# A change to a kernel

A Trainium2 kernel in raw Bass. Each change is traced through the code before it is run; then its result is given, and at the end why.

## The inputs

From the reference program:

~~~python
kernel_name = 'mk_seq_postln_d2_jaxref_r8_927d2f'
~~~

The reference program's inputs, by name, type and shape:

~~~text
L0_attn_x: float32 [4, 512, 256]
L0_attn_wq: float32 [256, 2048]
L0_attn_w_down: float32 [256, 128]
L0_attn_w_up: float32 [128, 4096]
L0_attn_wo: float32 [2048, 256]
L0_ffn_W_router: float32 [256, 8]
L0_ffn_W_gate: float32 [256, 688]
L0_ffn_W_up: float32 [256, 688]
L0_ffn_W_down: float32 [688, 256]
L0_ffn_sA_gate: float32 [256, 8]
L0_ffn_sB_gate: float32 [8, 688]
L0_ffn_sA_up: float32 [256, 8]
L0_ffn_sB_up: float32 [8, 688]
L0_ffn_sA_down: float32 [688, 8]
L0_ffn_sB_down: float32 [8, 256]
L0_ffn_A_gate: float32 [8, 256, 8]
L0_ffn_B_gate: float32 [8, 8, 688]
L0_ffn_A_up: float32 [8, 256, 8]
L0_ffn_B_up: float32 [8, 8, 688]
L0_ffn_A_down: float32 [8, 688, 8]
L0_ffn_B_down: float32 [8, 8, 256]
L0_ffn_expert_bias: float32 [8]
L1_attn_Wq: float32 [256, 2048]
L1_attn_Wk: float32 [256, 2048]
L1_attn_Wv: float32 [256, 2048]
L1_attn_Wo: float32 [2048, 256]
L1_attn_bo: float32 [256]
L1_ffn_gate_w: float32 [64, 256]
L1_ffn_w_gate: float32 [64, 256, 176]
L1_ffn_w_up: float32 [64, 256, 176]
L1_ffn_w_down: float32 [64, 176, 256]
L1_ffn_sw_gate: float32 [256, 352]
L1_ffn_sw_up: float32 [256, 352]
L1_ffn_sw_down: float32 [352, 256]
~~~

## The kernel

This version passes the check below. Parts that the changes do not touch are left out, as marked.

~~~python
from contextlib import ExitStack
import numpy as np
import concourse.bass as bass
from concourse import mybir
ALU = mybir.AluOpType
ACT = mybir.ActivationFunctionType
AX_X = mybir.AxisListType.X
F32 = mybir.dt.float32
F32R = mybir.dt.float32r
BF16 = mybir.dt.bfloat16
U32 = mybir.dt.uint32
P = 128
BATCH, T, D = 4, 512, 256
# ... lines 14 to 43 left out
def program(nc, io, out):
    ctx = ExitStack()
    with ctx:
# ... lines 47 to 51 left out
        ps = ctx.enter_context(nc.psum_tensor("ps", [P, 8, 512], F32))
        BS, BA, BW, BO = 0, 2, 4, 7
# ... lines 54 to 88 left out
        pT = place("pT", 164, [P, TPB - 1, T], F32R)
# ... lines 90 to 220 left out
        ptlo_ready = sem("ptlo_ready")
        transposed, pt_copied, pv_done, ot_copied = sem("transposed"), sem("pt_copied"), sem("pv_done"), sem("ot_copied")
# ... lines 223 to 631 left out
        def _(act):
            def copy(o, i):
                return nc.scalar.activation(o, i, ACT.Copy)
            def split_wq(g):
                act.wait_ge(wq_loaded, 16 * g + 16)
                nc.scalar.activation(wq[0][:], wq_in[:], ACT.Copy, scale=SCALE).then_inc(wq_hi, 1)
            def split_wk(g):
                act.wait_ge(wk_loaded, 16 * g + 16)
                copy(wk[0][:], wk_in[:]).then_inc(wk_hi, 1)
            def x_halves(b):
                for k in range(KD):
                    act.wait_ge(x_turned, 2 * b + k + 1)
                    copy(xT[0][:, k, b * T:(b + 1) * T], ps[:, 2 * b + k, :]).then_inc(xhi_ready, 1)
            def c_halves(b):
                act.wait_ge(c_ready, b + 1)
                copy(cT[0][:, b * T:(b + 1) * T], ps[:, b, :]).then_inc(chi_ready, 1)
            nc.scalar.dma_start(wd_in[:], io["L0_attn_w_down"].rearrange("(k p) n -> p k n", p=P)).then_inc(wd_loaded, 16)
            act.wait_ge(consts_ready, 5)
            copy(identr[:], ident[:]).then_inc(consts_ready, 1)
            x_halves(0)
            act.wait_ge(wd_loaded, 16)
            copy(wd[0][:], wd_in[:]).then_inc(wd_hi, 1)
            x_halves(1)
            x_halves(2)
            c_halves(0)
            x_halves(3)
            for b in range(1, BATCH):
                c_halves(b)
            split_wq(0)
            split_wk(0)
            for b in range(BATCH):
                act.wait_ge(c_turned, b + 1)
                copy(c_tok[0][:, b, :, :], ps[:, 4 + b, 0:(TPB - 1) * P].rearrange("p (i l) -> p i l", i=TPB - 1))
                copy(c_end[:, b, :], ps[:, 4 + b, (TPB - 1) * P:T]).then_inc(ctok_ready, 1)
            for j in range(4):
                act.wait_ge(wv_turned, j + 1)
                copy(wvT[:, 4 * j:4 * j + 4, :], ps[:, (0, 1, 4, 5)[j], :].rearrange("p (i l) -> p i l", i=4)).then_inc(wvT_ready, 1)
            for j in range(8):
                act.wait_ge(u_ready, j + 1)
                copy(U[:, 2 * j:2 * j + 2, :], ps[:, (6, 7, 0, 1, 4, 5, 6, 7)[j], :].rearrange("p (i l) -> p i l", i=2)).then_inc(u_copied, 1)
            def ffn_weights_halves(n):
                if n == 4:
                    act.wait_ge(gu_loaded, 32)
                    act.wait_ge(proj_ready, PROJECTIONS)
                if n == 5:
                    act.wait_ge(la_loaded, 8 * 16)
                if n == 6:
                    act.wait_ge(lb_loaded, 64)
                for m in w0_hi_at[n]:
                    halves, whole = w0_pieces[m]
                    copy(halves[0], whole).then_inc(w0_hi, 1)
            def x1_halves(b):
                for k in range(KD):
                    act.wait_ge(x1_turned, b * KD + (k + 1))
                    copy(x1T[b % 2][0][:, k, :], ps[:, x1_bank(b) + k, :]).then_inc(x1hi_ready, 1)
            def step(g, n, first, last):
                s = g * STEPS + n
                start = first and n == 0
                hh = n % 2
                def exps(i):
                    act.wait_ge(negmax_ready, 4 * s + i + 1)
                    if not (first and n < 2) and i == 0:
                        act.wait_ge(transposed, 3 * s - 3)
                    off = P * (i * (i + 1) // 2)
                    nc.scalar.activation(probs[hh][:, off:off + (i + 1) * P], ps[:, BS + i % 2, 0:(i + 1) * P], ACT.Exp,
                                         bias=nm[:, hh, i:i + 1], scale=-1.0,
                                         accum_out=rs[:, hh, i:i + 1]).then_inc(probs_ready, 1)
                exps(0)
                exps(1)
                if not start:
                    act.wait_ge(pv_done, s)
                    copy(oT[:], ps[:, BO, :]).then_inc(ot_copied, 1)
                exps(2)
                exps(3)
                if n == 3 and not last:
                    act.wait_ge(proj_ready, s + LOOK)
                    split_wq(g + 1)
                if n == 4 and not last:
                    act.wait_ge(proj_ready, s + LOOK)
                    split_wk(g + 1)
                act.wait_ge(transposed, 3 * s + 1)
                if not start:
                    act.wait_ge(pv_done, s)
                copy(pT[:, 0, 0:2 * P], ps[:, BW + 2, 0:2 * P])
                copy(pT[:, 1, P:2 * P], ps[:, BW + 2, 2 * P:3 * P]).then_inc(pt_copied, 1)
# ... lines 717 to 723 stand in the diff
                if last and n in w0_hi_at:
                    ffn_weights_halves(n)
            def pair(g, first, last):
                for n in range(STEPS):
                    step(g, n, first, last)
            pair(0, True, False)
            with act.Fori(1, PAIRS - 1) as g:
                pair(g, False, False)
            pair(PAIRS - 1, False, True)
            def scores0(b):
                act.wait_ge(logits_ready, b + 1)
                bank = logits_bank(b)
                nc.scalar.activation(sig[:].rearrange("p (k i) e -> p k i e", k=2),
                                     ps[:, bank:bank + 2, 0:2 * NA].rearrange("p k (i c) -> p k i c", i=2)[:, :, :, 0:E0],
                                     ACT.Sigmoid).then_inc(sig_ready, 1)
            def xa_halves(b):
                for w in range(2):
                    act.wait_ge(xa_turned, b * 2 + (w + 1))
                    copy(xaT[0][:, w, :], ps[0:NL, xa_bank(b) + w, :]).then_inc(xahi_ready, 1)
            def x2_halves(b, bank):
                for k in range(KD):
                    act.wait_ge(x2_turned, b * KD + (k + 1))
                    copy(x2T[b][0][:, k, :], ps[:, bank + k, :]).then_inc(x2Thi_ready, 1)
            def x2_rows(b):
                act.wait_ge(x2_ready, b * TPB + TPB)
                t = bass.ds(b * TPB, TPB)
                copy(x2[0][:, t, 0:D - 1], acc[:, t, 0:D - 1]).then_inc(x2hi_ready, 1)
            def ffn0(b, last):
                for m, (f, size) in enumerate(F0S):
                    act.wait_ge(gate_ready, b * FT0 + (m + 1))
                    if m >= 2:
                        act.wait_ge(hid_ready, b * FT0 + (m - 1))
                    nc.scalar.activation(gated[m % 2][0:size, :], ps[0:size, m % 2, :], ACT.Silu).then_inc(gated_ready, 1)
                    if m == 4 and not last:
                        x1_halves(b + 1)
                    if m == 3 and last:
                        x2_halves(0, 4)
                if not last:
                    scores0(b + 1)
                    xa_halves(b + 1)
                else:
                    x2_halves(1, 4)
                    x2_halves(2, 4)
                act.wait_ge(ha_turned, b + 1)
                copy(haT[:], ps[0:NL, 6, :]).then_inc(haT_ready, 1)
                if not last:
                    x2_rows(b)
            scores0(0)
            act.wait_ge(pv_done, STEPS * PAIRS)
            copy(oT[:], ps[:, BO, :]).then_inc(ot_copied, 1)
            xa_halves(0)
            for b in range(BATCH):
                ffn0(b, b == BATCH - 1)
            def relu(o, i):
                return nc.scalar.activation(o, i, ACT.Relu)
            def keys(n, p, bank=1):
                act.wait_ge(k_ready, 4 * n + (p + 1))
                if p == 0 and not (isinstance(n, int) and n == 0):
                    act.wait_ge(g_ready, 2 * n)
                relu(k3[0][:, p, :], ps[:, bank, :]).then_inc(khi_ready, 1)
            def grams(n, half):
                for k in (1, 0):
                    act.wait_ge(g_ready, 2 * n + (2 - k))
                    if k == 1 and not (isinstance(n, int) and n == 0):
                        act.wait_ge(kv_ready, n)
                        act.wait_ge(ksb_ready, 16 * n)
                    copy(g3[:, k, :], ps[:, 2 + k, :]).then_inc(g_copied, 1)
                    if k == 1:
                        act.wait_ge(g_copied, 2 * n + 1)
                        nc.scalar.dma_start(ks_dram[half:half + 1, :], g3[P - 1:P, 1, :]).then_inc(ks_stored, 16)
            def turned(u):
                act.wait_ge(qt_ready, u + 1)
                if not (isinstance(u, int) and u == 0):
                    act.wait_ge(out3_ready, u)
                copy(qn3[0][:], ps[:, 4, :].rearrange("p (j t) -> p j t", j=PPC)).then_inc(qnhi_ready, 1)
            def x3_halves(b):
                for k in range(KD):
                    act.wait_ge(x3_turned, b * KD + (k + 1))
                    copy(x3T[b][0][:, k, :], ps[:, x3_bank(b, k), :]).then_inc(x3hi_ready, 1)
            def chunk3(c, first, last):
                for b in range(BATCH):
                    n = c * BATCH + b
                    for i in range(TPB):
# ... lines 807 to 816 left out
                        if i == 0:
# ... lines 818 to 820 left out
                            for h in range(2):
                                r = slice(64 * h, 64 * h + 64)
                                copy(kvT[0][r, :, r], ps[r, 2, :].rearrange("p (j e) -> p j e", j=PPC)[:, :, r]).then_inc(kvhi_ready, 1)
                        if i == 1:
                            for k in range(2):
# ... lines 826 to 828 left out
                                copy(kvo[0][:, 2 * k:2 * k + 2, :], ps[:, 3 + 2 * k, :].rearrange("p (j n) -> p j n", j=2)
# ... lines 830 to 836 left out
                        if i == 3 and last and b == 2:
                            act.wait_ge(sw_loaded, 5 * 16)
                            act.wait_ge(gw_turned, 1)
                            copy(gwT[0][:], ps[:, 5, 0:KD * E1].rearrange("p (k e) -> p k e", k=KD)).then_inc(sw_hi, 1)
                            act.wait_ge(q_ready, (BLOCKS - 1) * TPB)
                            copy(sw[0][:], sw_in[:]).then_inc(sw_hi, 1)
# ... lines 843 to 874 left out
            def shared_rows(b, h):
# ... lines 876 to 878 left out
                copy(o, ps[:, shared_bank(b, h), :].rearrange("p (i n) -> p i n", i=2)).then_inc(shared_done, 1)
# ... lines 880 to 899 left out
            def turned_rows(s):
# ... lines 901 to 903 left out
                copy(xsT[s % 2][:], ps[:, 0, 0:KD * P].rearrange("p (k n) -> p k n", k=KD)).then_inc(xsT_ready, 1)
# ... lines 905 to 922 left out
            for s in range(GROUPS):
                act.wait_ge(hE_turned, s + 1)
                copy(hET[:], ps[0:IH, 0, 0:2 * P].rearrange("p (k n) -> p k n", k=2)).then_inc(hET_ready, 1)
# ... lines 926 to 946 left out
        def _(dve):
            def rest(o, whole, hi):
                return nc.vector.tensor_tensor(o, whole, hi.bitcast(F32), ALU.subtract)
            def split_wq(g):
                dve.wait_ge(wq_hi, g + 1)
                nc.vector.scalar_tensor_tensor(out=wq[1][:], in0=wq_in[:], scalar=SCALE, in1=wq[0][:].bitcast(F32),
                                               op0=ALU.mult, op1=ALU.subtract).then_inc(wq_lo, 1)
            def split_wk(g):
                dve.wait_ge(wk_hi, g + 1)
                rest(wk[1][:], wk_in[:], wk[0][:]).then_inc(wk_lo, 1)
            def products(idx, parity, early):
                dve.wait_ge(proj_ready, idx + 1)
                if not early:
                    dve.wait_ge(roped, 4 * idx - 4)
                for w in range(2):
                    nc.vector.tensor_tensor(prod[parity][w][:], ps[:, BA:BA + 2, :],
                                            rope[:, w:w + 1, :].broadcast_to([P, 2, T]), ALU.mult).then_inc(products_ready, 1)
            def x_rests(b):
                for k in range(KD):
                    dve.wait_ge(xhi_ready, 2 * b + k + 1)
                    rest(xT[1][:, k, b * T:(b + 1) * T], ps[:, 2 * b + k, :],
                         xT[0][:, k, b * T:(b + 1) * T]).then_inc(xlo_ready, 1)
            def c_rests(b):
                dve.wait_ge(chi_ready, b + 1)
                rest(cT[1][:, b * T:(b + 1) * T], ps[:, b, :], cT[0][:, b * T:(b + 1) * T]).then_inc(clo_ready, 1)
            x_rests(0)
            dve.wait_ge(wd_hi, 1)
            rest(wd[1][:], wd_in[:], wd[0][:]).then_inc(wd_lo, 1)
            x_rests(1)
            x_rests(2)
            c_rests(0)
            x_rests(3)
            for b in range(1, BATCH):
                c_rests(b)
            split_wq(0)
            split_wk(0)
            for b in range(BATCH):
                dve.wait_ge(ctok_ready, b + 1)
                rest(c_tok[1][:, b, :, :], ps[:, 4 + b, 0:(TPB - 1) * P].rearrange("p (i l) -> p i l", i=TPB - 1),
                     c_tok[0][:, b, :, :]).then_inc(clo_ready, 1)
            dve.wait_ge(rope_loaded, 16)
            dve.wait_ge(consts_ready, 5)
            for idx in range(LOOK - 1):
                products(idx, idx % 2, idx < 2)
            done = [0, 0]
            def link(ins):
                done[1] += 1
                return ins.then_inc(dchain, 1)
            def settle():
                dve.wait_ge(dchain, done[0] + done[1])
            def settle_by_memset():
                settle()
                nc.vector.memset(scratch[:], 0.0)
            def tiles(b):
                return [acc[:, bass.ds(b * TPB + i, 1), :] for i in range(TPB)]
            def statistics(tiles, n):
                nc.vector.memset(scratch[:], 0.0)
                for i, a in enumerate(tiles):
                    link(nc.vector.bn_stats(stat[:, i, :], a))
                settle_by_memset()
                for i in range(len(tiles)):
                    link(nc.vector.bn_aggr(meanvar[:, i, :], stat[:, i, :]))
                settle()
                nc.vector.tensor_scalar(vareps[:], meanvar[:, :, 1], EPS, None, ALU.add).then_inc(var_ready, 1)
                if n is not None:
                    dve.wait_ge(rstd_ready, n)
            def step(g, n, first, last):
                s = g * STEPS + n
                hh = n % 2
                def top(i):
                    dve.wait_ge(scores_ready, 4 * s + i + 1)
                    dve.sem_inc(scores_seen, 1)
                    row = ps[:, BS + i % 2, 0:(i + 1) * P]
                    nc.vector.tensor_tensor_reduce(out=row, in0=row, in1=causal[:, T - (i + 1) * P:T], scale=-1.0, scalar=-MASKED,
                                                   op0=ALU.add, op1=ALU.min, accum_out=nm[:, hh, i:i + 1]).then_inc(negmax_ready, 1)
                top(0)
                top(1)
                if n <= STEPS - LOOK or not last:
                    products(s + (LOOK - 1), (n + 1) % 2, False)
                top(2)
                top(3)
                if not (first and n == 0):
# ... lines 1029 to 1039 stand in the diff
                    split_wq(g + 1)
                if n == 4 and not last:
                    split_wk(g + 1)
                if last:
                    if n == 2:
                        dve.wait_ge(acc_added, 4 * s)
                        statistics(tiles(0), None)
                    if n == 3:
                        dve.wait_ge(rstd_ready, 1)
                        for i, a in enumerate(tiles(0)):
                            nc.vector.tensor_scalar(a, a, meanvar[:, i, 0:1], rstd[:, i:i + 1],
                                                    ALU.subtract, ALU.mult).then_inc(x1_ready, 1)
                    if n == 6:
                        x1_rests(0)
                    if n in w0_lo_at:
                        for m in w0_lo_at[n]:
                            halves, whole = w0_pieces[m]
                            dve.wait_ge(w0_hi, w0_first + m + 1)
                            rest(halves[1], whole, halves[0]).then_inc(w0_lo, 1)
            def x1_rests(b):
                for k in range(KD):
                    dve.wait_ge(x1hi_ready, b * KD + (k + 1))
                    rest(x1T[b % 2][1][:, k, :], ps[:, x1_bank(b) + k, :], x1T[b % 2][0][:, k, :]).then_inc(x1lo_ready, 1)
            def add(s, n):
                b, hh = n // 2, n % 2
                dve.wait_ge(rinv_ready, s + 1)
                for i in range(TPB):
                    dve.wait_ge(out_ready, 2 * s + i // 2 + 1)
                    if i == 0 and (not isinstance(s, int) or s > 0):
                        dve.wait_ge(acc_added, 4 * s)
                    a = acc[:, b * TPB + i, :]
                    nc.vector.scalar_tensor_tensor(out=a, in0=ps[:, BW + i // 2, (i % 2) * D:(i % 2 + 1) * D],
                                                   scalar=rinv[:, hh, i:i + 1], in1=a,
                                                   op0=ALU.mult, op1=ALU.add).then_inc(acc_added, 1)
            def pair(g, first, last):
                for n in range(STEPS):
                    step(g, n, first, last)
            pair(0, True, False)
            with dve.Fori(1, PAIRS - 1) as g:
                pair(g, False, False)
            pair(PAIRS - 1, False, True)
            def norm1(b):
                statistics(tiles(b), 2 * b)
                dve.wait_ge(x1_turned, 2 * b)
                for i, a in enumerate(tiles(b)):
                    nc.vector.tensor_scalar(x1s[:, i, :], a, meanvar[:, i, 0:1], rstd[:, i:i + 1],
                                            ALU.subtract, ALU.mult).then_inc(x1_ready, 1)
                for i, a in enumerate(tiles(b)):
                    link(nc.vector.tensor_scalar(a, a, meanvar[:, i, 0:1], rstd[:, i:i + 1], ALU.subtract, ALU.mult))
            def route0(b):
                bank = logits_bank(b)
                dve.wait_ge(sig_ready, b + 1)
                link(nc.vector.tensor_tensor(biased[:], sig[:], ebias[:].rearrange("p (a e) -> p a e", a=1).broadcast_to([P, TPB, E0]),
                                             ALU.add))
                settle_by_memset()
                for i in range(TPB):
                    link(nc.vector.max(top8[:, i, :], biased[:, i, :]))
                settle_by_memset()
                for i in range(TPB):
                    link(nc.vector.max_index(topi[:, i, :], top8[:, i, :], biased[:, i, :]))
                settle()
                link(nc.vector.tensor_copy(topf[:], topi[:]))
                settle()
                for n, o in enumerate((one0, one1)):
                    link(nc.vector.tensor_tensor(o[:], iota8[:, 0:E0].rearrange("p (a e) -> p a e", a=1).broadcast_to([P, TPB, E0]),
                                                 topf[:, :, n:n + 1].broadcast_to([P, TPB, E0]), ALU.is_equal))
                settle()
                link(nc.vector.tensor_tensor(one0[:], one0[:], one1[:], ALU.add))
                settle()
                link(nc.vector.tensor_tensor(picked[:], one0[:], sig[:], ALU.mult))
                settle()
                link(nc.vector.tensor_reduce(den[:], picked[:], AX_X, ALU.add))
                settle()
                link(nc.vector.tensor_scalar(den[:], den[:], 1e-8, float(R0), ALU.add, ALU.mult))
                settle()
                link(nc.vector.reciprocal(den[:], den[:]))
                settle()
                link(nc.vector.tensor_tensor(wnext[:, :, 1:1 + E0], picked[:],
                                             den[:].rearrange("p (i a) -> p i a", a=1).broadcast_to([P, TPB, E0]), ALU.mult))
                settle()
# ... lines 1120 to 1491 left out
                add_sums(b)
                statistics16(b, fin, lambda: last_shift(b - 1))
            last_tiles()
        @block.tensor
        def _(pe):
            def mm3(o, lhs, rhs, start, stop):
                for j, (a, c) in enumerate(HALVES):
                    last = pe.matmul(o, lhs(a), rhs(c), start=start and j == 0, stop=stop and j == 2)
                return last
            def turn_x(b):
                pe.wait_ge(x_in[b], 16)
                for k in range(KD):
                    for i in range(TPB):
                        last = pe.transpose(ps[:, 2 * b + k, i * P:(i + 1) * P],
                                            acc[:, b * TPB + i, k * P:(k + 1) * P], ident[:])
                    last.then_inc(x_turned, 1)
            def latent(b):
                pe.wait_ge(xlo_ready, 2 * b + 2)
                for k in range(KD):
                    last = mm3(ps[:, b, :], lambda a: wd[a][:, k, :],
                               lambda c: xT[c][:, k, b * T:(b + 1) * T], k == 0, k == KD - 1)
                last.then_inc(c_ready, 1)
            pe.wait_ge(consts_ready, 5)
            for _ in range(12):
                pe.transpose(ps[:, 7, 0:P], ident[:], ident[:])
            turn_x(0)
            turn_x(1)
            turn_x(2)
            pe.wait_ge(wd_lo, 1)
            latent(0)
            turn_x(3)
            for b in range(1, BATCH):
                latent(b)
            for b in range(BATCH):
                if b == 0:
                    pe.wait_ge(consts_ready, 6)
                pe.wait_ge(clo_ready, b + 1)
                for i in range(TPB):
                    t0 = b * T + i * P
                    for h in range(2):
                        last = pe.matmul(ps[:, 4 + b, i * P:(i + 1) * P], cT[h][:, t0:t0 + P], identr[:],
                                         start=h == 0, stop=h == 1)
                last.then_inc(c_turned, 1)
            def project(which, b, idx, g):
                if not (isinstance(idx, int) and idx == 0):
                    pe.wait_ge(products_ready, 2 * idx)
                pe.wait_ge(wq_lo if which == 0 else wk_lo, g + 1)
                t = slice(b * T, (b + 1) * T)
                for half in range(2):
                    o = ps[:, BA + half, :]
                    if which == 0:
                        for k in range(KD):
                            last = mm3(o, lambda a: wq[a][:, k, half:2 * DH:2], lambda c: xT[c][:, k, t], k == 0, k == KD - 1)
                    else:
                        last = mm3(o, lambda a: wk[a][:, half:2 * DH:2], lambda c: cT[c][:, t], True, True)
                last.then_inc(proj_ready, 1)
            def turn_wv():
                pe.wait_ge(wvo_loaded, 32)
                for j in range(4):
                    if j == 2:
                        pe.wait_ge(ctok_ready, 4)
                        pe.wait_ge(clo_ready, BATCH + 4)
                    for i in range(4):
                        last = pe.transpose(ps[:, (0, 1, 4, 5)[j], i * P:(i + 1) * P], wv[:, 4 * j + i, :], ident[:])
                    last.then_inc(wv_turned, 1)
            def multiply_wv_wo(j):
                pe.wait_ge(wvT_ready, max(j // 2 + 1, (1, 1, 1, 2, 3, 4, 1, 1)[j]))
                if j >= 6:
                    pe.wait_ge(u_copied, j - 5)
                for i in range(2):
                    last = pe.matmul(ps[:, (6, 7, 0, 1, 4, 5, 6, 7)[j], i * D:(i + 1) * D], wvT[:, 2 * j + i, :],
                                     wo[:, 2 * j + i, :], start=True, stop=True)
                last.then_inc(u_ready, 1)
            project(0, 0, 0, 0)
            turn_wv()
            multiply_wv_wo(0)
            for idx in range(1, LOOK):
                project(idx % 2, idx // 2, idx, 0)
                for j in range(3 * idx - 2, min(3 * idx + 1, 8)):
                    multiply_wv_wo(j)
# ... lines 1572 to 1584 stand in the diff
                    last = pe.matmul(ps[:, BO, k * P:T], c_tok[0][:, b, k, :], pT_low[:, k, k * P:T],
                                     start=False, stop=k == TPB - 2)
                last.then_inc(pv_done, 1)
            def project_out(s, g, n):
                pe.wait_ge(ot_copied, s + 1)
                for i in range(TPB):
                    last = pe.matmul(ps[:, BW + i // 2, (i % 2) * D:(i % 2 + 1) * D], oT[:, i * P:(i + 1) * P],
                                     U[:, bass.ds(2 * g + n % 2, 1), :], start=True, stop=True)
                    if i % 2:
                        last.then_inc(out_ready, 1)
            def turn_x1(b):
                pe.wait_ge(x1_ready, b * TPB + TPB)
                if b:
                    pe.wait_ge(xalo_ready, b * 2)
                rows_in = x1s if b else acc
                for k in range(KD):
                    for i in range(TPB):
                        last = pe.transpose(ps[:, x1_bank(b) + k, i * P:(i + 1) * P], rows_in[:, i, k * P:(k + 1) * P], ident[:])
                    last.then_inc(x1_turned, 1)
            def step(g, n, first, last_pair):
                s = g * STEPS + n
                b, hh = n // 2, n % 2
                before = (s - 1, g if n else g - 1, (n - 1) % STEPS)
                def scores(i):
                    if not (first and n == 0 and i < 2):
                        pe.wait_ge(probs_ready, 4 * s + i - 1)
                    bank = BS + i % 2
                    pe.matmul(ps[:, bank, 0:(i + 1) * P], qT[:, hh, b, i * P:(i + 1) * P], kT[:, hh, b, 0:(i + 1) * P],
                              start=True, stop=True).then_inc(scores_ready, 1)
                pe.wait_ge(roped, g * (4 * STEPS) + 4 * (2 * b + 2))
                scores(0)
                scores(1)
                if not (first and n == 0):
                    pv_and(before[0], before[2])
                scores(2)
                scores(3)
                if not (first and n == 0):
                    project_out(*before)
                if n + LOOK < STEPS or not last_pair:
                    project((n + LOOK) % 2, (n + LOOK) // 2 % BATCH, s + LOOK, g if n + LOOK < STEPS else g + 1)
                if n == 6 and last_pair:
                    pe.wait_ge(products_ready, 2 * PROJECTIONS)
                    turn_x1(0)
                for i in range(TPB):
                    pe.wait_ge(probs_ready, 4 * s + i + 1)
                    if first and n == 0 and i == 0:
                        pe.wait_ge(u_copied, 8)
                    if not (first and n == 0):
                        if i == 0:
                            pe.wait_ge(ptlo_ready, 3 * s - 2)
                        if i >= 2:
                            pe.wait_ge(acc_added, 4 * s - 4 + 2 * (i - 1))
                    bank = BW + (2, 2, 0, 1)[i]
                    for k in range(i + 1):
                        at = k if i != 1 else k + 1
                        off = P * (i * (i + 1) // 2 + k)
                        last = pe.transpose(ps[:, bank, at * P:(at + 1) * P], probs[hh][:, off:off + P], ident[:])
                    if i:
                        last.then_inc(transposed, 1)
            def pair(g, first, last):
                for n in range(STEPS):
                    step(g, n, first, last)
            pair(0, True, False)
            with pe.Fori(1, PAIRS - 1) as g:
                pair(g, False, False)
            pair(PAIRS - 1, False, True)
            def first_products(b):
                pe.wait_ge(x1lo_ready, b * KD + KD)
                if b:
                    pe.wait_ge(xa_ready, b * TPB)
                for i in range(TPB):
                    for k in range(KD):
                        last = mm3(ps[:, logits_bank(b) + i // 2, (i % 2) * NA:(i % 2 + 1) * NA],
                                   lambda a: x1T[b % 2][a][:, k, i * P:(i + 1) * P], lambda c: la[c][:, k, :], k == 0, k == KD - 1)
                last.then_inc(logits_ready, 1)
            def turn_xa(b):
                pe.wait_ge(xa_ready, b * TPB + TPB)
                pe.wait_ge(x1lo_ready, b * KD + KD)
                for w in range(2):
                    for i in range(TPB):
# ... lines 1665 to 2084 left out
~~~

## The check

Each version is built for the chip and then run in the instruction-level simulator with its race detector on. The run must end, and the outputs must be finite and agree with the reference within bounds. A version can fail by a data race, a semaphore race, a deadlock, NaN or inf, wrong values, a read of memory that it has not written, or a refusal by the build. The simulator fills memory that was never written with NaN and refuses most reads of bytes that still belong to an earlier tile.

## Change 1, to the kernel above

~~~diff
--- before.py
+++ after.py
@@ -717,7 +717,7 @@
                 act.wait_ge(transposed, 3 * s + 2)
                 copy(pT[:, :, 2 * P:3 * P], ps[:, BW, 0:3 * P].rearrange("p (k q) -> p k q", q=P)).then_inc(pt_copied, 1)
                 act.wait_ge(transposed, 3 * s + 3)
-                copy(pT[:, :, 3 * P:4 * P], ps[:, BW + 1, 0:3 * P].rearrange("p (k q) -> p k q", q=P))
+                copy(pT[:, :, 3 * P:4 * P], ps[:, BW + 1, 0:3 * P].rearrange("p (k q) -> p k q", q=P)).then_inc(pt_copied, 1)
                 copy(pT_end[:], ps[:, BW + 1, 3 * P:4 * P]).then_inc(pt_copied, 1)
                 if last and n == 6:
                     x1_halves(0)
@@ -1029,11 +1029,11 @@
                     add(s - 1, (n - 1) % STEPS)
                 dve.wait_ge(probs_ready, 4 * s + 4)
                 nc.vector.reciprocal(rinv[:, hh, :], rs[:, hh, :]).then_inc(rinv_ready, 1)
-                dve.wait_ge(pt_copied, 3 * s + 1)
+                dve.wait_ge(pt_copied, 4 * s + 1)
                 rest(pT_low[:, 0, 0:2 * P], ps[:, BW + 2, 0:2 * P], pT[:, 0, 0:2 * P])
                 rest(pT_low[:, 1, P:2 * P], ps[:, BW + 2, 2 * P:3 * P], pT[:, 1, P:2 * P]).then_inc(ptlo_ready, 1)
                 for i in (2, 3):
-                    dve.wait_ge(pt_copied, 3 * s + i)
+                    dve.wait_ge(pt_copied, 4 * s + 2 * i - 2)
                     q = slice(i * P, (i + 1) * P)
                     rest(pT_low[:, :, q], ps[:, BW + i - 2, 0:3 * P].rearrange("p (k q) -> p k q", q=P), pT[:, :, q]).then_inc(ptlo_ready, 1)
                 if n == 3 and not last:
@@ -1572,13 +1572,14 @@
             pe.wait_ge(u_copied, 4)
             def pv_and(s, n):
                 b = n // 2
-                pe.wait_ge(pt_copied, 3 * s + 3)
+                pe.wait_ge(pt_copied, 4 * s + 3)
                 if not isinstance(s, int) or s > 0:
                     pe.wait_ge(ot_copied, s)
                 for k in range(TPB - 1):
                     for h in range(2):
                         pe.matmul(ps[:, BO, k * P:T], c_tok[h][:, b, k, :], pT[:, k, k * P:T],
                                   start=k == 0 and h == 0, stop=False)
+                pe.wait_ge(pt_copied, 4 * s + 4)
                 pe.matmul(ps[:, BO, 3 * P:T], c_end[:, b, :], pT_end[:], start=False, stop=False)
                 pe.wait_ge(ptlo_ready, 3 * s + 3)
                 for k in range(TPB - 1):
~~~

### Trace

1. Hunks in order.
 - ACT step, pT copies: the `pT[:, :, 3 * P:4 * P]` copy gains `.then_inc(pt_copied, 1)`, so a step gives four increments instead of three. Touches pT, pT_end, bank BW+1 = 5.
 - DVE step, the rests: waits become `4 * s + 1` and `4 * s + 2 * i - 2` for i in (2, 3). Touches pT_low, banks 6, 4, 5.
 - PE `pv_and`: the first wait becomes `4 * s + 3`; a new wait `4 * s + 4` stands before the `pT_end` matmul. Touches BO = bank 7.

2. Counting ACT's increments.
 - In step s, the `pT[:, 1, P:2 * P]` copy gives 4s+1, the `2 * P:3 * P` copy 4s+2, the `3 * P:4 * P` copy 4s+3, and the pT_end copy 4s+4.
 - s=0: 1, 2, 3, 4. A middle step, s=20 (g=2, n=4): 81 to 84. A last step, s = STEPS·PAIRS − 1, ends at 4·STEPS·PAIRS.
 - None of the four copies stands under a condition, so the base 4s holds in the first pair, inside `act.Fori(1, PAIRS - 1)` and in the last pair.
 - The printed lines name no other incrementer of pt_copied.

3. DVE trips. For i=2, `4 * s + 2 * i - 2` is 4s+2; for i=3 it is 4s+4.
 - At s=0 the waits are 1, 2, 4; at s=20 they are 81, 82, 84.
 - Could DVE read bank 5 while ACT still reads it? The PSUM page of the Trainium skill makes even two reads from different engines in one bank and quadrant a collision. The ACT readers of bank 5 are the copies that give 4s+3 and 4s+4. DVE waits for 4s+4, so both are complete.
 - For i=2 DVE reads bank 4, and the ACT copy from bank 4 is the one that gives 4s+2; ACT has moved to bank 5. Bank 6 is released at 4s+1 in the same way.

4. PE `pv_and(s)`, first part. After 4s+3 the matmuls read `pT[:, k, k * P:T]`.
 - k=0 needs columns 0 to 4P: 0:2P, 2P:3P and 3P:4P come from the increments up to 4s+3. k=1 starts at P, written by `pT[:, 1, P:2 * P]`. k=2 starts at 2P.
 - The copy of `pT[:, 0, 0:2 * P]` carries no increment of its own. Does 4s+1 cover it? The skill describes ScalarE's queue as strict FIFO and a semaphore update attached to an engine instruction as firing on completion; this copy stands ahead of the incrementing one in that queue, and the hunk does not alter the pair.
 - While these matmuls run, ACT may still copy pT_end from bank 5. PE writes bank 7 and ACT reads bank 5, so the banks differ; the SBUF bytes of pT and pT_end are separate destinations in the code.

5. PE second part. The matmul on `pT_end[:]` follows `pe.wait_ge(pt_copied, 4 * s + 4)`, the increment on the pT_end copy itself. The low matmuls still wait for `ptlo_ready, 3 * s + 3`; DVE's three increments per step are unchanged (i=1, 2, 3).
 - Does a wait in the middle of the accumulation group harm it? The group already holds the ptlo_ready wait. The other matmuls printed as writing BO all lie in this function, so no foreign `start` clears the bank 7 bits between them.

6. Next-trip overwrites. ACT's pT and pT_end writes of step s wait `pv_done, s`, which the last matmul of pv_and(s−1) increments; that follows every read of pT and pT_end.
 - `project_out(s)` overwrites banks 4 and 5. It comes after the whole of pv_and(s) on PE, thus after 4s+4 and ptlo_ready 3s+3, so both readers have left.
 - Transposes into bank 6 still wait `ptlo_ready, 3 * s - 2`.

7. Can the new wait hang? pv_and(s−1) runs in PE step s after scores(1). Its needed value 4(s−1)+4 comes from ACT step s−1, which waits `transposed, 3 * (s - 1) + 3`, issued by PE at the end of step s−1. ACT needs `pv_done` only to s−1 there. No cycle appears. The DVE wait for 4s+4 asks for the same copy, pT_end, as 3s+3 did.

8. Values and legality. The ceiling of four per step is one that `negmax_ready` (4s+4) already reaches, and `4 * s` with a loop register is formed elsewhere, as in `4 * s + i + 1`. No new operand or tile appears. Any user of pt_copied in left-out lines cannot be inspected.

9. Weighing: no printed line keeps the old stride of three. The riskiest new access is PE reading pT while ACT fills pT_end; the pT reads are closed by `4 * s + 3` and the pT_end read by `4 * s + 4`. The forecast is a pass.

Verdict before the run: it passes the check (chance of passing: 95 in 100).

### Result

The version passed the check. It also gave the right result on a Trainium2 chip.

## Why change 1 passed

A near version failed with a data race:

~~~text
PsumBankConflict: PSUM bank conflict (core 0): DVE READ(ps) and the earlier Activation READ(ps) both use PSUM bank 5, partitions 0-31, and nothing orders them: the earlier instruction is Activation instruction #46 and engine DVE is only synchronized with Activation instructions through #45.
Prior Instruction I-1244 : ACT Activation out=[dt.float32@pT_end_set:[[128, 128], [1, 128]]] in=[dt.float32@ps_set+2944:[[4096, 128], [1, 128]], 0, 1, 0] func=ActivationFunctionType.Copy  update:S[pt_copied]++1
[cut]
~~~

From that version to this one:

~~~diff
--- before.py
+++ after.py
@@ -1034,5 +1034,5 @@
                 rest(pT_low[:, 1, P:2 * P], ps[:, BW + 2, 2 * P:3 * P], pT[:, 1, P:2 * P]).then_inc(ptlo_ready, 1)
                 for i in (2, 3):
-                    dve.wait_ge(pt_copied, 4 * s + i)
+                    dve.wait_ge(pt_copied, 4 * s + 2 * i - 2)
                     q = slice(i * P, (i + 1) * P)
                     rest(pT_low[:, :, q], ps[:, BW + i - 2, 0:3 * P].rearrange("p (k q) -> p k q", q=P), pT[:, :, q]).then_inc(ptlo_ready, 1)
~~~

The change splits the last increment of a step in two, so the place most easily broken is the release of PSUM bank 5 (`BW + 1`). ACT reads that bank twice: in the `pT[:, :, 3 * P:4 * P]` copy, now reaching 4s+3, and in `copy(pT_end[:], ps[:, BW + 1, 3 * P:4 * P])`, reaching 4s+4. For i=3 DVE reads the same bank, and `dve.wait_ge(pt_copied, 4 * s + 2 * i - 2)` asks for 4s+4, so both ACT reads are complete. For i=2 it gives 4s+2, the bank 4 copy.

The near version had `4 * s + i`: the same 4s+2 for i=2, but 4s+3 for i=3. That let DVE in while the pT_end copy could still be reading. The message names exactly this: Activation #46, writing `pT_end_set`, against a DVE read, with DVE synchronized only through #45.

The deciding rule is in the PSUM skill page, and the message agrees: two engines in one bank and quadrant collide, reads against reads included. On PE, `4 * s + 3` covers pT, and the added `4 * s + 4` covers pT_end.

The trace in hindsight. The forecast was right, and step 3 decided it: it put 4s+4 against both ACT readers of bank 5 and cited the read-against-read rule, the very fault of the near version. Recounted, ACT gives 4s+1 to 4s+4, and the DVE waits are 4s+1, 4s+2, 4s+4; at s=20 the increments are 81 to 84 and the waits 81, 82, 84. Step 8 left users of pt_copied in the left-out lines open; the pass shows that none broke this run. The order that step 4 relies on for the first pT copy, which has no increment of its own, raised no error in the run either.

To carry over. When one semaphore increment is split so that PE may start earlier, recount every waiter, and hold any engine that reads the same PSUM bank until the last reader's increment, even if the bytes it needs were copied earlier.
